# A change to a kernel

A Trainium2 kernel in raw Bass. Each change is traced through the code before it is run; then its result is given, and at the end why.

## The inputs

From the reference program:

~~~python
kernel_name = 'mk_decoder_postln_d1_seqx_r8_56c187'
~~~

The reference program's inputs, by name, type and shape:

~~~text
x: float32 [16, 128, 128]
ctx_1024: float32 [16, 128, 128]
L0_attn_W_Q: float32 [16, 64, 128]
L0_attn_b_Q: float32 [16, 64]
L0_attn_W_K: float32 [16, 64, 128]
L0_attn_b_K: float32 [16, 64]
L0_attn_W_V: float32 [16, 64, 128]
L0_attn_b_V: float32 [16, 64]
L0_attn_W_O: float32 [16, 128, 64]
L0_attn_b_O: float32 [128]
L0_xattn_Wq: float32 [1024, 128]
L0_xattn_bq: float32 [1024]
L0_xattn_Wk: float32 [1024, 128]
L0_xattn_bk: float32 [1024]
L0_xattn_Wv: float32 [1024, 128]
L0_xattn_bv: float32 [1024]
L0_xattn_Wo: float32 [128, 1024]
L0_xattn_bo: float32 [128]
L0_ffn_routing_token: float32 [128]
L0_ffn_light_gamma: float32 [128]
L0_ffn_light_w1: float32 [128, 64]
L0_ffn_light_b1: float32 [64]
L0_ffn_light_w2: float32 [64, 128]
L0_ffn_light_b2: float32 [128]
L0_ffn_heavy_gamma: float32 [128]
L0_ffn_heavy_w1: float32 [128, 512]
L0_ffn_heavy_b1: float32 [512]
L0_ffn_heavy_w2: float32 [512, 128]
L0_ffn_heavy_b2: float32 [128]
~~~

## The kernel

This version passes the check below. Parts that the changes do not touch are left out, as marked.

~~~python
from contextlib import ExitStack
import concourse.bass as bass
from concourse import mybir
B, T, D = 16, 128, 128
H, DH = 16, 64
HD = H * DH
NC = HD // 128
HALF = T // 2
IH, J, K = 2, 4, 8
FH, FL = 512, 64
NF = FH // 128 + 1
GB = 4
BANK = 512
EPS = 1e-5
NG = B // GB
def build(nc, x_nat, x_t, ctx_t, w_qk, w_v, w_o, b_qk, b_v, b_o,
          w2_q, w2_k, w2_v, w2_o, b2_q, b2_k, b2_v, b2_o,
          w_up, g_light, g_heavy, w_down, w_down_light, b_up, bd_light, bd_heavy,
          ident_in, perm_in, mask_in, out):
    fp32 = mybir.dt.float32
    fp32r = mybir.dt.float32r
    ALU = mybir.AluOpType
    ACT = mybir.ActivationFunctionType
    AX = mybir.AxisListType
    ctx = ExitStack()
    with ctx:
        def sb(name, shape, dtype=fp32):
            return ctx.enter_context(nc.sbuf_tensor(name, shape, dtype))
        def sem(name):
            return ctx.enter_context(nc.semaphore(name))
# ... lines 31 to 35 left out
        wq2 = sb("wq2", [128, HD])
# ... lines 37 to 44 left out
        bk2 = sb("bk2", [128, NC])
# ... lines 46 to 51 left out
        ident = sb("ident", [128, 128])
# ... lines 53 to 75 left out
        x1t = sb("x1t", [128, T])
        qb = sb("qb", [128, HALF * 2 * H])
        kt2 = sb("kt2", [128, GB * H * HALF])
# ... lines 79 to 96 left out
        xn = sb("xn", [T, D])
        x2b = sb("x2b", [T, B * D])
        xnt = sb("xnt", [128, B * T])
# ... lines 100 to 106 left out
        ps = ctx.enter_context(nc.psum_tensor("ps", [128, 8 * BANK], fp32))
        def bank(n, cols=BANK, banks=1):
            return ps[:, n * BANK:n * BANK + (banks - 1) * BANK + cols]
        T_BANK = [7, 0, 1, 6]
        PV_BANK = [7, 0]
        V_BANK = [1, 6]
        S_BANK = [7, 0, 1, 6]
        X2T_BANK = 6
        V2, O, PT2, X1T, PV2, Q2, O2, S2 = [2, 3], 4, 5, 2, [3, 4], [5, 2], 3, 4
        BLOCK_BANKS = {"A": [4, 5, 2, 3], "B": [2, 3, 4, 5], "C": [2, 3, 4, 5], "D": [2, 3, 4, 5],
                       "E": [2, 3, 4, 5], "F": [2, 3, 4, 5]}
        def dve_count(group, blk, r):
            return 8 * group + 2 * "ABCD".index(blk) + r + 1
        def act_count(group, blk, r):
            return 8 * group + 2 * "ABCD".index(blk) + r - 1
        H_BANK, Y_BANK = [0, 1], 7
        in_xres = [sem(f"in_xres{i}") for i in range(2)]
        in_xg, in_cg = sem("in_xg"), sem("in_cg")
        in_wqk = [sem(f"in_wqk{i}") for i in range(4)]
        in_bqk = sem("in_bqk")
        in_wv = sem("in_wv")
        in_ident = sem("in_ident")
# ... lines 129 to 133 left out
        in_wq2 = sem("in_wq2")
        in_bqk2 = sem("in_bqk2")
# ... lines 136 to 145 left out
        mm_x1t, mm_k2, mm_q2, mm_v2, mm_s2 = (sem(n) for n in ("mm_x1t", "mm_k2", "mm_q2", "mm_v2", "mm_s2"))
        mm_pt2, mm_pv2, mm_o2, mm_x2t = (sem(n) for n in ("mm_pt2", "mm_pv2", "mm_o2", "mm_x2t"))
        mm_h, mm_y = sem("mm_h"), sem("mm_y")
        qk_by_dve, qk_by_act = sem("qk_by_dve"), sem("qk_by_act")
        v_ready, max_ready, exp_ready = (sem(n) for n in ("v_ready", "max_ready", "exp_ready"))
        inv_ready, p_ready, pt_ready, ot_ready = (sem(n) for n in ("inv_ready", "p_ready", "pt_ready", "ot_ready"))
        xres_ready, sum1_ready, stats1_ready, mv1_ready = (sem(n) for n in ("xres_ready", "sum1_ready", "stats1_ready", "mv1_ready"))
        ve1_ready, rs1_ready, x1_ready, x1b_ready, x1t_ready = (sem(n) for n in ("ve1_ready", "rs1_ready", "x1_ready", "x1b_ready", "x1t_ready"))
        k2_ready, q2_ready, v2s_ready, s2_ready = (sem(n) for n in ("k2_ready", "q2_ready", "v2s_ready", "s2_ready"))
        mx2_ready, sub2_ready, exp2_ready, sum2_ready, inv2_ready, p2_ready = (
            sem(n) for n in ("mx2_ready", "sub2_ready", "exp2_ready", "sum2_ready", "inv2_ready", "p2_ready"))
        pb_ready, ot2_ready = sem("pb_ready"), sem("ot2_ready")
        sum2x_ready, stats2_ready, mv2_ready, ve2_ready, rs2_ready = (
            sem(n) for n in ("sum2x_ready", "stats2_ready", "mv2_ready", "ve2_ready", "rs2_ready"))
        x2_ready, ss_ready, ssm_ready, rn_ready, xn_ready, xnt_ready, x2b_ready = (
            sem(n) for n in ("x2_ready", "ss_ready", "ssm_ready", "rn_ready", "xn_ready", "xnt_ready", "x2b_ready"))
        zeroed, half_set, bq_scaled, wup_scaled, bd_summed = (sem(n) for n in ("zeroed", "half_set", "bq_scaled", "wup_scaled", "bd_summed"))
        ht_ready, y_read, stats3_ready, mv3_ready, ve3_ready, rs3_ready, out_ready = (
            sem(n) for n in ("ht_ready", "y_read", "stats3_ready", "mv3_ready", "ve3_ready", "rs3_ready", "out_ready"))
        block = ctx.enter_context(nc.Block())
        FIRST_LOOPED, LAST_LOOPED, LAST = 2, 13, B + 1
        def run_steps(eng, step):
            for s in range(FIRST_LOOPED):
                step(s, s // 2, s // GB, s % GB, s < B, 1 <= s <= B, s >= 2)
            with eng.Fori(0, (LAST_LOOPED + 1 - FIRST_LOOPED) // GB) as i:
                for n in range(FIRST_LOOPED, FIRST_LOOPED + GB):
                    step(GB * i + n, GB // 2 * i + n // 2, i + n // GB, n % GB, True, True, True)
            for s in range(LAST_LOOPED + 1, LAST):
                step(s, s // 2, s // GB, s % GB, s < B, 1 <= s <= B, s >= 2)
        SPLITS = ([(wqk, wqk_hi, wqk_lo, u, in_wqk[u]) for u in range(4)] + [(wv, wv_hi, wv_lo, u, in_wv) for u in range(2)] +
# ... lines 176 to 178 left out
        def _(sp):
# ... lines 180 to 186 left out
            sp.dma_start(wo[:], w_o).then_inc(in_wo, 16)
            sp.dma_start(wq2[:], w2_q).then_inc(in_wq2, 16)
            sp.dma_start(wo2[:], w2_o).then_inc(in_wo2, 16)
            def step(s, h, g, phase, a, bc, d):
                b_par = 1 - phase % 2
                if a and bc and not (isinstance(s, int) and s == B - 1):
                    sp.wait_ge(sum1_ready, s)
                    sp.dma_start(xres[b_par][:], x_nat[bass.ds(s + 1, 1)].rearrange("b p t -> p (b t)")).then_inc(in_xres[b_par], 16)
                if phase == 2 and not (isinstance(s, int) and g == NG - 1):
                    sp.wait_ge(x_lo, g + 1)
                    sp.dma_start(xg[:], x_t[bass.ds(g + 1, 1)].rearrange("g p t -> p (g t)")).then_inc(in_xg, 16)
                    sp.wait_ge(c_lo, g + 1)
                    sp.dma_start(cg[:], ctx_t[bass.ds(g + 1, 1)].rearrange("g p t -> p (g t)")).then_inc(in_cg, 16)
                if bc:
                    if d:
                        sp.wait_ge(mm_pv2, 2 * s - 2)
                    else:
                        sp.wait_ge(v2s_ready, 2 * s)
                    for j in range(J):
                        for pp in range(2):
                            for ih in range(IH):
                                first = pp * HALF + ih * K * J + j
                                col = ((j * 2 + pp) * IH + ih) * DH
                                sp.dma_start(v2[:, col:col + DH],
                                             v2s[first:first + (K - 1) * J + 1:J, :].rearrange("k (g d) -> k g d", g=H)
                                             ).then_inc(v2_moved, 16)
# ... lines 213 to 220 left out
        def _(pool):
# ... lines 222 to 238 left out
            def softmax2(s):
                pool.wait_ge(mx2_ready, s - 1)
                nc.gpsimd.tensor_tensor(s2v, s2v, mx2[:].unsqueeze(2).to_broadcast([128, IH * K, H]),
                                        ALU.subtract).then_inc(sub2_ready, 1)
                pool.wait_ge(inv2_ready, s - 1)
                nc.gpsimd.tensor_tensor(s2v, s2v, inv2[:].unsqueeze(2).to_broadcast([128, IH * K, H]),
                                        ALU.mult).then_inc(p2_ready, 1)
            def rstd2(s):
                pool.wait_ge(mv2_ready, s - 1)
                nc.gpsimd.tensor_tensor(ve2[:], mv2[:, 1:2], eps[:, 0:1], ALU.add).then_inc(ve2_ready, 1)
                pool.wait_ge(ve2_ready, s - 1)
                nc.gpsimd.tensor_tensor(rs2[:], ve2[:], minus_half[:, 0:1], ALU.pow).then_inc(rs2_ready, 1)
            def rms2(s):
                pool.wait_ge(ssm_ready, s - 1)
                nc.gpsimd.tensor_tensor(rn[:], ssm[:], minus_half[:, 0:1], ALU.pow).then_inc(rn_ready, 1)
                nc.gpsimd.tensor_tensor(x2b[:, bass.ds((s - 2) * D, D)], x2[:], bdl_row[:], ALU.add).then_inc(x2b_ready, 1)
            def step(s, h, g, phase, a, bc, d):
                par, b_par = phase % 2, 1 - phase % 2
                if a:
                    pool.wait_ge(in_xres[par], 16 * (h + 1))
                    nc.gpsimd.tensor_tensor(xres[par][:], xres[par][:], bo_row[:], ALU.add).then_inc(xres_ready, 1)
                if d:
                    softmax2(s)
                if bc:
                    pool.wait_ge(mv1_ready, s)
                    nc.gpsimd.tensor_tensor(ve1[:], mv1[:, 1:2], eps[:, 0:1], ALU.add).then_inc(ve1_ready, 1)
                    pool.wait_ge(ve1_ready, s)
                    nc.gpsimd.tensor_tensor(rs1[:], ve1[:], minus_half[:, 0:1], ALU.pow).then_inc(rs1_ready, 1)
                    pool.wait_ge(x1_ready, s)
                    nc.gpsimd.tensor_tensor(x1b[b_par][:], x1[:], bo2_row[:], ALU.add).then_inc(x1b_ready, 1)
                for half in range(2):
                    if a:
                        pool.wait_ge(inv_ready, 2 * s + half + 1)
                        ph = p[:, half * 8 * T:(half + 1) * 8 * T].rearrange("q (h k) -> q h k", h=8)
                        nc.gpsimd.tensor_tensor(ph, ph, row_inv[:, 8 * half:8 * half + 8].unsqueeze(2).to_broadcast([T, 8, T]),
                                                ALU.mult).then_inc(p_ready, 1)
                    if d and half == 0:
                        rstd2(s)
                if d:
                    rms2(s)
            run_steps(pool, step)
            for g in range(B // GB):
# ... lines 281 to 285 left out
                pool.wait_ge(mv3_ready, g + 1)
                nc.gpsimd.tensor_tensor(ve3[:], mv3[:].rearrange("p (b m) -> p b m", m=2)[:, :, 1], eps[:], ALU.add).then_inc(ve3_ready, 1)
                pool.wait_ge(ve3_ready, g + 1)
                nc.gpsimd.tensor_tensor(rs3[:], ve3[:], minus_half[:], ALU.pow).then_inc(rs3_ready, 1)
        @block.scalar
        def _(act):
            for tile, src, s_in in ((bqk[:], b_qk, in_bqk), (xres[0][:], x_nat[0], in_xres[0]), (ident[:], ident_in, in_ident),
                                    (bv[:], b_v, in_bv), (perm[:], perm_in, in_perm), (bk2[:], b2_k, in_bqk2),
                                    (bq2[:], b2_q, in_bqk2), (mask[:], mask_in, in_mask), (xres[1][:], x_nat[1], in_xres[1])):
                act.dma_start(tile, src).then_inc(s_in, 16)
            def split_hi(n):
                tile, hi, _, u, loaded = SPLITS[n]
                act.wait_ge(loaded, 16)
                nc.scalar.activation(hi[:, u * BANK:(u + 1) * BANK], tile[:, u * BANK:(u + 1) * BANK], ACT.Copy).then_inc(w_hi, 1)
            def x_high(group):
                act.wait_ge(in_xg, 16 * group + 16)
                nc.scalar.activation(xg_hi[:], xg[:], ACT.Copy).then_inc(x_hi, 1)
            def c_high(group):
                act.wait_ge(in_cg, 16 * group + 16)
                nc.scalar.activation(cg_hi[:], cg[:], ACT.Copy).then_inc(c_hi, 1)
            def qk_out(group, blk):
                for r in (2, 3):
                    u = 4 * "ABCD".index(blk) + r
                    dst = (qt if u < NC else kt)[:, (u % NC) * GB * T:(u % NC + 1) * GB * T]
                    act.wait_ge(mm_qk, 16 * group + u + 1)
                    nc.scalar.activation(dst, bank(BLOCK_BANKS[blk][r]), ACT.Identity, bias=bqk[:, u:u + 1],
                                         scale=DH ** -0.5 if u < NC else 1.0).then_inc(qk_by_act, 1)
            def exp2(s):
                act.wait_ge(sub2_ready, s - 1)
                nc.scalar.activation(s2[:], s2[:], ACT.Exp, scale=DH ** -0.5).then_inc(exp2_ready, 1)
            def regrouped(s, ih):
                act.wait_ge(mm_pv2, 2 * (s - 2) + ih + 1)
                nc.scalar.activation(
                    ot2[:].rearrange("p (k h e) -> p k h e", k=K, h=H)[:, :, :, ih * J:(ih + 1) * J].rearrange("p k h j -> p j k h"),
                    bank(PV2[ih]).rearrange("p (j k h) -> p j k h", j=J, k=K), ACT.Copy).then_inc(ot2_ready, 1)
            def normed_x2(s):
                act.wait_ge(rn_ready, s - 1)
                nc.scalar.activation(xn[:], x2[:], ACT.Copy, scale=rn[:, 0:1]).then_inc(xn_ready, 1)
            def x2_transposed(s):
                act.wait_ge(mm_x2t, s - 1)
                nc.scalar.activation(xnt[:, bass.ds((s - 2) * T, T)], bank(X2T_BANK, T), ACT.Copy).then_inc(xnt_ready, 1)
            def step(s, h, g, phase, a, bc, d):
                par, b_par = phase % 2, 1 - phase % 2
                def transposed(u):
                    act.wait_ge(mm_t, 4 * s - 4 + u + 1)
                    nc.scalar.activation(pt[:, u * BANK:(u + 1) * BANK], bank(T_BANK[u]), ACT.Copy).then_inc(pt_ready, 1)
                def exponentials(q):
                    act.wait_ge(max_ready, 4 * s + q + 1)
                    for pos in range(4):
                        hd = 8 * (q // 2) + 2 * pos + q % 2
                        last = nc.scalar.activation(p[:, hd * T:(hd + 1) * T], bank(S_BANK[q])[:, pos * T:(pos + 1) * T], ACT.Exp,
                                                    bias=neg_max[:, hd:hd + 1], accum_out=row_sum[:, hd:hd + 1])
                    last.then_inc(exp_ready, 1)
                static = isinstance(s, int)
                if static and s == 0:
                    x_high(0)
                    split_hi(0)
                    split_hi(1)
                    act.wait_ge(bq_scaled, 1)
                    qk_out(0, "A")
                    split_hi(2)
                    qk_out(0, "B")
                    split_hi(3)
                if bc:
                    transposed(0)
                    transposed(1)
                if phase == 0 and a:
                    qk_out(g, "C")
                if static and s == 0:
                    split_hi(4)
                    split_hi(5)
                if d:
                    exp2(s)
                if bc:
                    transposed(2)
# ... lines 361 to 367 left out
                if a:
                    for u in range(2):
                        act.wait_ge(mm_v, 2 * s + u + 1)
                        nc.scalar.activation(v[:, u * BANK:(u + 1) * BANK], bank(V_BANK[u]), ACT.Copy).then_inc(v_ready, 1)
                    if phase == 3 and not static:
                        act.wait_ge(mm_v, 2 * s + 2)
                        x_high(g + 1)
                    exponentials(0)
                if phase == 0 and bc and a:
                    act.wait_ge(mm_v2, 2 * s)
                    c_high(g)
                if bc:
                    act.wait_ge(mm_x1t, s)
                    nc.scalar.activation(x1t[:], bank(X1T, T), ACT.Copy).then_inc(x1t_ready, 1)
                if a:
                    exponentials(1)
# ... lines 384 to 394 left out
                if bc:
                    act.wait_ge(mm_s2, s)
                    sp2 = bank(S2, BANK, 2).rearrange("p (i g j) -> p i g j", g=H, j=J)
                    for j in range(J):
                        last = nc.scalar.activation(s2[32 * j:32 * j + 32, :].rearrange("p (i g) -> p i g", g=H),
                                                    sp2[32 * j:32 * j + 32, :, :, j], ACT.Copy)
                    last.then_inc(s2_ready, 1)
                if d:
                    normed_x2(s)
                if phase == 3 and not static:
                    qk_out(g + 1, "B")
                if d:
                    x2_transposed(s)
            run_steps(act, step)
            act.wait_ge(in_ffn, 8 * 16)
            for g in range(B // GB):
                if g == 0:
                    exp2(LAST)
                if g == 1:
                    regrouped(LAST, 0)
                    regrouped(LAST, 1)
                if g == 3:
                    normed_x2(LAST)
                    x2_transposed(LAST)
                for c in range(NF):
                    m = 128 if c < NF - 1 else FL
                    act.wait_ge(mm_h, NF * g + c + 1)
                    nc.scalar.activation(ht[c][0:m, :], bank(H_BANK[(NF * g + c) % 2])[0:m, :], ACT.Gelu,
                                         bias=bup[0:m, c:c + 1]).then_inc(ht_ready, 1)
        @block.vector
        def _(dve):
            dve.wait_ge(in_bqk, 16)
            nc.vector.tensor_scalar(bqk[:, 0:NC], bqk[:, 0:NC], DH ** -0.5, None, ALU.mult).then_inc(bq_scaled, 1)
            dve.wait_ge(bq_scaled, 1)
            s2v = s2[:].rearrange("p (i g) -> p i g", g=H)
            def split_lo(n):
                tile, hi, lo, u, _ = SPLITS[n]
                cols = slice(u * BANK, (u + 1) * BANK)
                dve.wait_ge(w_hi, n + 1)
                nc.vector.tensor_tensor(lo[:, cols], tile[:, cols], hi[:, cols].bitcast(fp32), ALU.subtract).then_inc(w_lo, 1)
            def x_low(group):
                dve.wait_ge(x_hi, group + 1)
                nc.vector.tensor_tensor(xg_lo[:], xg[:], xg_hi[:].bitcast(fp32), ALU.subtract).then_inc(x_lo, 1)
            def c_low(group):
                dve.wait_ge(c_hi, group + 1)
                nc.vector.tensor_tensor(cg_lo[:], cg[:], cg_hi[:].bitcast(fp32), ALU.subtract).then_inc(c_lo, 1)
            def qk_out(group, blk):
                for r in (0, 1):
                    u = 4 * "ABCD".index(blk) + r
                    dst = (qt if u < NC else kt)[:, (u % NC) * GB * T:(u % NC + 1) * GB * T]
                    dve.wait_ge(mm_qk, 16 * group + u + 1)
                    nc.vector.tensor_scalar(dst, bank(BLOCK_BANKS[blk][r]), DH ** -0.5 if u < NC else 1.0, bqk[:, u:u + 1],
                                            ALU.mult, ALU.add).then_inc(qk_by_dve, 1)
            def k2_out(group, blk):
                for r in range(4):
                    c = 4 * "EF".index(blk) + r
                    dve.wait_ge(mm_k2, 8 * group + c + 1)
                    src = bank(BLOCK_BANKS[blk][r]).rearrange("p (b e t) -> p b e t", b=GB, e=2)
                    for h2 in range(2):
                        rows = slice(64 * h2, 64 * h2 + 64)
                        for pp in range(2):
                            o = kt2[64 * pp:64 * pp + 64, :].rearrange("p (b g t) -> p b g t", b=GB, g=H)[:, :, 2 * c + h2, :]
                            last = nc.vector.tensor_scalar(o, src[rows, :, pp, :], bk2[rows, c:c + 1], None, ALU.add)
                    last.then_inc(k2_ready, 1)
            def max2(s):
                dve.wait_ge(s2_ready, s - 1)
                nc.vector.reduce_max(mx2[:], s2v, AX.X).then_inc(mx2_ready, 1)
            def sums2(s):
                dve.wait_ge(exp2_ready, s - 1)
                nc.vector.reduce_sum(sum2[:], s2v, AX.X).then_inc(sum2_ready, 1)
                dve.wait_ge(sum2_ready, s - 1)
                nc.vector.reciprocal(inv2[:], sum2[:]).then_inc(inv2_ready, 1)
            def block_diagonal(s, ih):
                dve.wait_ge(mm_pt2, s - 1)
                o = pb[:, ih * 1024:(ih + 1) * 1024].rearrange("p (q k h) -> p q k h", q=2 * J, k=K)
                i = bank(PT2)[:, ih * 128:(ih + 1) * 128].rearrange("p (q h) -> p q h", h=H)
                nc.vector.tensor_tensor(o, i.unsqueeze(2).to_broadcast([128, 2 * J, K, H]),
                                        mask[:].unsqueeze(1).unsqueeze(3).to_broadcast([128, 2 * J, K, H]),
                                        ALU.mult).then_inc(pb_ready, 1)
            def stats2(s, par):
                dve.wait_ge(mm_o2, s - 1)
                dve.wait_ge(x1b_ready, s - 1)
                nc.vector.tensor_tensor(t2[:], bank(O2, D), x1b[par][:], ALU.add).then_inc(sum2x_ready, 1)
                dve.wait_ge(sum2x_ready, s - 1)
                nc.vector.bn_stats(st2[:], t2[:]).then_inc(stats2_ready, 1)
                dve.wait_ge(bq_scaled, 1)
                dve.wait_ge(stats2_ready, s - 1)
                nc.vector.bn_aggr(mv2[:], st2[:]).then_inc(mv2_ready, 1)
            def x2_out(s):
                dve.wait_ge(rs2_ready, s - 1)
                nc.vector.tensor_scalar(x2[:], t2[:], mv2[:, 0:1], rs2[:, 0:1], ALU.subtract, ALU.mult).then_inc(x2_ready, 1)
                dve.wait_ge(x2_ready, s - 1)
                nc.vector.tensor_tensor_reduce(out=sq[:], in0=x2[:], in1=x2[:], scale=1.0, scalar=0.0,
                                               op0=ALU.mult, op1=ALU.add, accum_out=ss[:, 0:1]).then_inc(ss_ready, 1)
                dve.wait_ge(ss_ready, s - 1)
                nc.vector.tensor_scalar(ssm[:], ss[:], 1e-24, None, ALU.max).then_inc(ssm_ready, 1)
            def step(s, h, g, phase, a, bc, d):
                par, b_par = phase % 2, 1 - phase % 2
                static = isinstance(s, int)
                def q2_out(u):
                    dve.wait_ge(mm_q2, 2 * s - 2 + u + 1)
                    src = bank(Q2[u]).rearrange("p (c e t) -> p c e t", c=4, e=2)
                    for h2 in range(2):
                        rows = slice(64 * h2, 64 * h2 + 64)
                        for pp in range(2):
                            o = qb[64 * pp:64 * pp + 64, :].rearrange("p (t e h) -> p t e h", e=2, h=H)[:, :, pp, 8 * u + h2:8 * u + 8:2]
                            last = nc.vector.tensor_tensor(o, src[rows, :, pp, :].rearrange("p c t -> p t c"),
                                                           bq2[rows, 4 * u:4 * u + 4].unsqueeze(1).to_broadcast([64, HALF, 4]), ALU.add)
                    last.then_inc(q2_ready, 1)
                def score_max(q):
                    first = 8 * (q // 2) + q % 2
                    dve.wait_ge(mm_s, 4 * s + q + 1)
                    nc.vector.reduce_max(neg_max[:, first:first + 7:2], bank(S_BANK[q]).rearrange("p (h k) -> p h k", h=4),
                                         AX.X, negate=True).then_inc(max_ready, 1)
# ... lines 509 to 576 left out
                if bc:
                    if static and s == 1:
                        dve.wait_ge(zeroed, 1)
                        dve.wait_ge(in_bqk2, 32)
                    q2_out(0)
                if a:
                    dve.wait_ge(exp_ready, 4 * s + 2)
                    nc.vector.reciprocal(row_inv[:, 0:8], row_sum[:, 0:8]).then_inc(inv_ready, 1)
                if bc:
                    q2_out(1)
                if phase == 3 and not static:
                    qk_out(g + 1, "A")
                if d:
                    stats2(s, par)
                    x2_out(s)
                if a:
                    dve.wait_ge(exp_ready, 4 * s + 4)
                    nc.vector.reciprocal(row_inv[:, 8:16], row_sum[:, 8:16]).then_inc(inv_ready, 1)
                if static and s == 0:
                    split_lo(8)
                    split_lo(9)
                    dve.wait_ge(in_bqk2, 32)
                if phase == 0 and a:
                    k2_out(g, "E")
# ... lines 601 to 607 left out
            def norm3(g):
# ... lines 609 to 611 left out
                if g:
                    dve.wait_ge(out_ready, g)
                nc.vector.tensor_tensor(t3[:], bank(Y_BANK), x2b[:, g * (GB * D):(g + 1) * (GB * D)], ALU.add).then_inc(y_read, 1)
                dve.wait_ge(y_read, g + 1)
                for bb in range(GB):
# ... lines 617 to 639 left out
        def _(pe):
            def product3(out_cols, w_hi_cols, w_lo_cols, m_hi, m_lo):
                nc.tensor.matmul(out_cols, w_hi_cols, m_hi, start=True, stop=False)
                nc.tensor.matmul(out_cols, w_hi_cols, m_lo, start=False, stop=False)
                return nc.tensor.matmul(out_cols, w_lo_cols, m_hi, start=False, stop=True)
            def project_qk(group, blk, before):
                for r in range(4):
                    u = 4 * "ABCD".index(blk) + r
                    before(r)
                    cols = slice(u * 128, (u + 1) * 128)
                    product3(bank(BLOCK_BANKS[blk][r]), wqk_hi[:, cols], wqk_lo[:, cols], xg_hi[:], xg_lo[:]).then_inc(mm_qk, 1)
            def project_k2(group, blk, before):
                for r in range(4):
                    c = 4 * "EF".index(blk) + r
                    before(r)
                    cols = slice(c * 128, (c + 1) * 128)
                    product3(bank(BLOCK_BANKS[blk][r]), wk2_hi[:, cols], wk2_lo[:, cols], cg_hi[:], cg_lo[:]).then_inc(mm_k2, 1)
            def transpose_p2(s):
                pe.wait_ge(p2_ready, s - 1)
                for ih in range(IH):
                    last = nc.tensor.transpose(bank(PT2)[:, ih * 128:(ih + 1) * 128], s2[:, ih * 128:(ih + 1) * 128], ident[:])
                last.then_inc(mm_pt2, 1)
            def weighted_v2(s, ih):
                pe.wait_ge(pb_ready, 2 * (s - 2) + ih + 1)
                for q in range(2 * J):
                    pp = q % 2
                    last = nc.tensor.matmul(bank(PV2[ih])[64 * pp:64 * pp + 64, (q // 2) * 128:(q // 2 + 1) * 128],
                                            v2[:, (q * IH + ih) * DH:(q * IH + ih + 1) * DH],
                                            pb[:, (ih * 2 * J + q) * 128:(ih * 2 * J + q + 1) * 128], start=True, stop=True)
                last.then_inc(mm_pv2, 1)
            def project_o2(s):
                pe.wait_ge(ot2_ready, 2 * (s - 2) + 2)
                for k in range(K):
                    last = nc.tensor.matmul(bank(O2, D), ot2[:, k * 128:(k + 1) * 128], wo2[:, k * D:(k + 1) * D],
                                            start=k == 0, stop=k == K - 1)
                last.then_inc(mm_o2, 1)
            def transpose_x2(s):
                pe.wait_ge(xn_ready, s - 1)
                nc.tensor.transpose(bank(X2T_BANK, T), xn[:], ident[:]).then_inc(mm_x2t, 1)
            def step(s, h, g, phase, a, bc, d):
                par, b_par = phase % 2, 1 - phase % 2
                static = isinstance(s, int)
                def read(r, before):
                    group, blk = before
                    if r < 2:
                        pe.wait_ge(qk_by_dve, dve_count(group, blk, r))
                    else:
                        pe.wait_ge(qk_by_act, act_count(group, blk, r))
                def ring_wait(r):
                    if phase == 0 and a:
                        read(r, (g, "D"))
                    elif phase == 1 and a:
                        pe.wait_ge(k2_ready, 8 * g + 4 + r + 1)
                    elif r == 2:
                        pe.wait_ge(s2_ready, s - 1)
                def transpose_p(u):
                    if u % 2 == 0:
                        pe.wait_ge(p_ready, 2 * s - 2 + u // 2 + 1)
                    if u == 3:
                        pe.wait_ge(pt_ready, 4 * s - 4 + 1)
                    for i in range(4):
                        hd = 4 * u + i
                        last = nc.tensor.transpose(bank(T_BANK[u])[:, i * T:(i + 1) * T], p[:, hd * T:(hd + 1) * T], ident[:])
                    last.then_inc(mm_t, 1)
                if static and s == 0:
                    pe.wait_ge(x_lo, 1)
# ... lines 706 to 714 left out
                    transpose_p(1)
                if phase == 0 and a:
                    project_qk(g, "C", lambda r: read(r, (g, "B")))
                    if static and s == 0:
                        pe.wait_ge(w_lo, WQK_SPLIT[3])
                if phase == 1 and a:
                    project_k2(g, "F", lambda r: pe.wait_ge(k2_ready, 8 * g + r + 1))
                if bc:
                    transpose_p(2)
                    transpose_p(3)
                if phase == 0 and a:
                    project_qk(g, "D", lambda r: read(r, (g, "C")))
                if bc:
                    for u in range(2):
                        pe.wait_ge(pt_ready, 4 * s - 4 + 2 * u + 2)
                        if u == 0:
                            pe.wait_ge(v_ready, 2 * s)
# ... lines 732 to 736 left out
                if a:
                    if static and s == 0:
                        pe.wait_ge(w_lo, WV_SPLIT)
                    if bc:
                        pe.wait_ge(pt_ready, 4 * s)
                    own = slice(phase * T, (phase + 1) * T)
                    for u in range(2):
                        cols = slice(u * BANK, (u + 1) * BANK)
                        nc.tensor.matmul(bank(V_BANK[u]), xg_lo[:, own], wv_hi[:, cols], start=True, stop=False)
                        nc.tensor.matmul(bank(V_BANK[u]), xg_hi[:, own], wv_hi[:, cols], start=False, stop=False)
                        nc.tensor.matmul(bank(V_BANK[u]), xg_hi[:, own], wv_lo[:, cols], start=False, stop=True).then_inc(mm_v, 1)
                if bc:
                    if static and s == 1:
                        pe.wait_ge(w_lo, WV2_SPLIT)
                    own = slice((phase - 1) % GB * T, ((phase - 1) % GB + 1) * T)
                    for u in range(2):
                        ring_wait(u)
                        cols = slice(u * BANK, (u + 1) * BANK)
                        nc.tensor.matmul(bank(V2[u]), cg_lo[:, own], wv2_hi[:, cols], start=True, stop=False)
                        nc.tensor.matmul(bank(V2[u]), cg_hi[:, own], wv2_hi[:, cols], start=False, stop=False)
                        nc.tensor.matmul(bank(V2[u]), cg_hi[:, own], wv2_lo[:, cols], start=False, stop=True).then_inc(mm_v2, 1)
                    if static and s == 1:
                        pe.wait_ge(in_wo, 16)
                    ring_wait(2)
                    pe.wait_ge(ot_ready, 2 * s)
                    for c in range(NC):
                        last = nc.tensor.matmul(bank(O, D), ot[:, c * T:(c + 1) * T], wo[:, c * D:(c + 1) * D],
                                                start=c == 0, stop=c == NC - 1)
                    last.then_inc(mm_o, 1)
                if d:
                    ring_wait(3)
                    transpose_p2(s)
                if a and phase == 0:
                    read(1, (g, "D"))
                    read(3, (g, "D"))
                if a:
                    for half in range(2):
                        if half == 1:
                            pe.wait_ge(v_ready, 2 * s + 2)
                        for i in range(8):
                            hd = 8 * half + i
                            rows = slice(64 * (i % 2), 64 * (i % 2) + 64)
                            cols = slice(((hd // 2) * GB + phase) * T, ((hd // 2) * GB + phase + 1) * T)
# ... lines 780 to 783 left out
                if bc:
                    if static and s == 1:
                        pe.wait_ge(in_perm, 16)
                    pe.wait_ge(v2s_ready, 2 * s - 2 + 1)
                    pe.wait_ge(x1_ready, s)
                    nc.tensor.transpose(bank(X1T, T), x1[:], perm[:]).then_inc(mm_x1t, 1)
                if d:
                    pe.wait_ge(v2_moved, 16 * 16 * (s - 1))
                    pe.wait_ge(v2s_ready, 2 * s)
                    weighted_v2(s, 0)
                    pe.wait_ge(sum1_ready, s)
                    weighted_v2(s, 1)
                if bc:
                    if static and s == 1:
                        pe.wait_ge(in_wq2, 16)
                    pe.wait_ge(x1t_ready, s)
                    for u in range(2):
                        for c in range(4):
                            last = nc.tensor.matmul(bank(Q2[u])[:, c * T:(c + 1) * T],
                                                    wq2[:, (4 * u + c) * 128:(4 * u + c + 1) * 128], x1t[:], start=True, stop=True)
                        last.then_inc(mm_q2, 1)
                if d:
                    pe.wait_ge(in_wo2, 16)
                    project_o2(s)
                if phase == 3 and not static:
                    pe.wait_ge(x_lo, g + 2)
                    after = [lambda: None, lambda: pe.wait_ge(q2_ready, 2 * s - 1), lambda: pe.wait_ge(q2_ready, 2 * s),
                             lambda: pe.wait_ge(sum2x_ready, s - 1)]
                    project_qk(g + 1, "A", lambda r: after[r]())
                    read(0, (g + 1, "A"))
                    read(1, (g + 1, "A"))
                if bc:
                    pe.wait_ge(sum1_ready, s)
                    pe.wait_ge(q2_ready, 2 * s)
                    if phase == 1:
                        pe.wait_ge(k2_ready, 8 * g + 8)
                    for i in range(IH * K):
                        last = nc.tensor.matmul(bank(S2, BANK, 2)[:, i * H * J:(i + 1) * H * J],
                                                qb[:, i * 128:(i + 1) * 128],
                                                kt2[:].rearrange("p (b g t) -> p b g t", b=GB, g=H)[:, (phase - 1) % GB, :, J * i:J * i + J], start=True, stop=True)
                    last.then_inc(mm_s2, 1)
                if phase == 3 and not static:
                    project_qk(g + 1, "B", lambda r: read(r + 2, (g + 1, "A")) if r < 2 else pe.wait_ge(s2_ready, s))
                if phase == 0 and a:
                    if static and s == 0:
                        pe.wait_ge(w_lo, WK2_SPLIT)
                    pe.wait_ge(c_lo, g + 1)
                    def before_e(r):
                        if static and s == 0:
                            read(r, (0, "D"))
                        elif r == 1:
                            pe.wait_ge(sum2x_ready, s - 1)
                        elif r >= 2:
                            pe.wait_ge(s2_ready, s)
                    project_k2(g, "E", before_e)
                if d:
                    if a:
                        pe.wait_ge(exp_ready, 4 * s + 4)
                    transpose_x2(s)
            run_steps(pe, step)
            def up(g, c):
                m = 128 if c < NF - 1 else FL
                nc.tensor.matmul(bank(H_BANK[(NF * g + c) % 2])[0:m, :], wup[:, c * 128:c * 128 + m],
                                 xnt[:, g * (GB * T):(g + 1) * (GB * T)], start=True, stop=True).then_inc(mm_h, 1)
            def down(g, c):
                m = 128 if c < NF - 1 else FL
                pe.wait_ge(ht_ready, NF * g + c + 1)
                if c == 0 and g:
                    pe.wait_ge(y_read, g)
                for bb in range(GB):
                    w = wdn[:, c * D:(c + 1) * D] if c < NF - 1 else wdl[:]
                    last = nc.tensor.matmul(bank(Y_BANK)[:, bb * D:(bb + 1) * D], ht[c][0:m, bb * T:(bb + 1) * T], w,
                                            start=c == 0 and bb == 0, stop=c == NF - 1, skip_group_check=True)
                return last
            pe.wait_ge(wup_scaled, 2)
            for g in range(B // GB):
                if g == 0:
                    transpose_p2(LAST)
                if g == 1:
                    pe.wait_ge(v2_moved, 16 * 16 * B)
                    weighted_v2(LAST, 0)
                    weighted_v2(LAST, 1)
                if g == 2:
                    project_o2(LAST)
                if g == 3:
                    transpose_x2(LAST)
                pe.wait_ge(xnt_ready, GB * (g + 1))
                up(g, 0)
                up(g, 1)
                for c in range(NF):
                    last = down(g, c)
                    if c + 2 < NF:
                        up(g, c + 2)
                last.then_inc(mm_y, 1)
def kernel(x, ctx_1024, L0_attn_W_Q, L0_attn_b_Q, L0_attn_W_K, L0_attn_b_K, L0_attn_W_V, L0_attn_b_V, L0_attn_W_O,
# ... lines 879 to 884 left out
    def a(z):
        return np.ascontiguousarray(np.asarray(z))
    def chunks(z):
        return a(np.asarray(z).reshape(-1, 128).T)
# ... lines 889 to 929 left out
    args = {n: nc.dram_tensor(n, z.shape, mybir.dt.from_np(z.dtype), kind="ExternalInput").ap() for n, z in arrays.items()}
    out = nc.dram_tensor("out", (B, T, D), mybir.dt.float32, kind="ExternalOutput").ap()
# ... lines 932 to 935 left out
~~~

## The check

Each version is built for the chip and then run in the instruction-level simulator with its race detector on. The run must end, and the outputs must be finite and agree with the reference within bounds. A version can fail by a data race, a semaphore race, a deadlock, NaN or inf, wrong values, a read of memory that it has not written, or a refusal by the build. The simulator fills memory that was never written with NaN and refuses most reads of bytes that still belong to an earlier tile.

## Change 1, to the kernel above

~~~diff
--- before.py
+++ after.py
@@ -111,12 +111,18 @@
         PV_BANK = [7, 0]
         V_BANK = [1, 6]
         S_BANK = [7, 0, 1, 6]
-        X2T_BANK = 6
         V2, O, PT2, X1T, PV2, Q2, O2, S2 = [2, 3], 4, 5, 2, [3, 4], [5, 2], 3, 4
         BLOCK_BANKS = {"A": [4, 5, 2, 3], "B": [2, 3, 4, 5], "C": [2, 3, 4, 5], "D": [2, 3, 4, 5],
                        "E": [2, 3, 4, 5], "F": [2, 3, 4, 5]}
         def dve_count(group, blk, r):
             return 8 * group + 2 * "ABCD".index(blk) + r + 1
+        def k2_dve_count(group, blk, r):
+            return 4 * group + 2 * "EF".index(blk) + r + 1
+        def k2_act_count(group, blk, r):
+            return 4 * group + 2 * "EF".index(blk) + r - 1
+        def k2_half(c, h2, pp, kt2, src):
+            return (kt2[64 * pp:64 * pp + 64, :].rearrange("p (b g t) -> p b g t", b=GB, g=H)[:, :, 2 * c + h2, :],
+                    src.rearrange("p (b e t) -> p b e t", b=GB, e=2)[64 * h2:64 * h2 + 64, :, pp, :])
         def act_count(group, blk, r):
             return 8 * group + 2 * "ABCD".index(blk) + r - 1
         H_BANK, Y_BANK = [0, 1], 7
@@ -151,7 +157,8 @@
         inv_ready, p_ready, pt_ready, ot_ready = (sem(n) for n in ("inv_ready", "p_ready", "pt_ready", "ot_ready"))
         xres_ready, sum1_ready, stats1_ready, mv1_ready = (sem(n) for n in ("xres_ready", "sum1_ready", "stats1_ready", "mv1_ready"))
         ve1_ready, rs1_ready, x1_ready, x1b_ready, x1t_ready = (sem(n) for n in ("ve1_ready", "rs1_ready", "x1_ready", "x1b_ready", "x1t_ready"))
-        k2_ready, q2_ready, v2s_ready, s2_ready = (sem(n) for n in ("k2_ready", "q2_ready", "v2s_ready", "s2_ready"))
+        k2_by_dve, k2_by_act = sem("k2_by_dve"), sem("k2_by_act")
+        q2_ready, v2s_ready, s2_ready = (sem(n) for n in ("q2_ready", "v2s_ready", "s2_ready"))
         mx2_ready, sub2_ready, exp2_ready, sum2_ready, inv2_ready, p2_ready = (
             sem(n) for n in ("mx2_ready", "sub2_ready", "exp2_ready", "sum2_ready", "inv2_ready", "p2_ready"))
         pb_ready, ot2_ready = sem("pb_ready"), sem("ot2_ready")
@@ -163,7 +170,7 @@
         ht_ready, y_read, stats3_ready, mv3_ready, ve3_ready, rs3_ready, out_ready = (
             sem(n) for n in ("ht_ready", "y_read", "stats3_ready", "mv3_ready", "ve3_ready", "rs3_ready", "out_ready"))
         block = ctx.enter_context(nc.Block())
-        FIRST_LOOPED, LAST_LOOPED, LAST = 2, 13, B + 1
+        FIRST_LOOPED, LAST_LOOPED, LAST = 3, 14, B + 1
         def run_steps(eng, step):
             for s in range(FIRST_LOOPED):
                 step(s, s // 2, s // GB, s % GB, s < B, 1 <= s <= B, s >= 2)
@@ -192,7 +199,7 @@
                 if a and bc and not (isinstance(s, int) and s == B - 1):
                     sp.wait_ge(sum1_ready, s)
                     sp.dma_start(xres[b_par][:], x_nat[bass.ds(s + 1, 1)].rearrange("b p t -> p (b t)")).then_inc(in_xres[b_par], 16)
-                if phase == 2 and not (isinstance(s, int) and g == NG - 1):
+                if phase == 3 and not isinstance(s, int):
                     sp.wait_ge(x_lo, g + 1)
                     sp.dma_start(xg[:], x_t[bass.ds(g + 1, 1)].rearrange("g p t -> p (g t)")).then_inc(in_xg, 16)
                     sp.wait_ge(c_lo, g + 1)
@@ -310,6 +317,15 @@
                     act.wait_ge(mm_qk, 16 * group + u + 1)
                     nc.scalar.activation(dst, bank(BLOCK_BANKS[blk][r]), ACT.Identity, bias=bqk[:, u:u + 1],
                                          scale=DH ** -0.5 if u < NC else 1.0).then_inc(qk_by_act, 1)
+            def k2_out(group, blk):
+                for r in (2, 3):
+                    c = 4 * "EF".index(blk) + r
+                    act.wait_ge(mm_k2, 8 * group + c + 1)
+                    for h2 in range(2):
+                        for pp in range(2):
+                            dst, src = k2_half(c, h2, pp, kt2, bank(BLOCK_BANKS[blk][r]))
+                            last = nc.scalar.activation(dst, src, ACT.Identity, bias=bk2[64 * h2:64 * h2 + 64, c:c + 1])
+                    last.then_inc(k2_by_act, 1)
             def exp2(s):
                 act.wait_ge(sub2_ready, s - 1)
                 nc.scalar.activation(s2[:], s2[:], ACT.Exp, scale=DH ** -0.5).then_inc(exp2_ready, 1)
@@ -323,7 +339,7 @@
                 nc.scalar.activation(xn[:], x2[:], ACT.Copy, scale=rn[:, 0:1]).then_inc(xn_ready, 1)
             def x2_transposed(s):
                 act.wait_ge(mm_x2t, s - 1)
-                nc.scalar.activation(xnt[:, bass.ds((s - 2) * T, T)], bank(X2T_BANK, T), ACT.Copy).then_inc(xnt_ready, 1)
+                nc.scalar.activation(xnt[:, bass.ds((s - 2) * T, T)], bank(PT2)[:, 256:256 + T], ACT.Copy).then_inc(xnt_ready, 1)
             def step(s, h, g, phase, a, bc, d):
                 par, b_par = phase % 2, 1 - phase % 2
                 def transposed(u):
@@ -351,6 +367,8 @@
                     transposed(1)
                 if phase == 0 and a:
                     qk_out(g, "C")
+                if phase == 1 and a:
+                    k2_out(g, "F")
                 if static and s == 0:
                     split_hi(4)
                     split_hi(5)
@@ -372,6 +390,9 @@
                     if phase == 3 and not static:
                         act.wait_ge(mm_v, 2 * s + 2)
                         x_high(g + 1)
+                if not static or s > 2:
+                    x2_transposed(s - 1)
+                if a:
                     exponentials(0)
                 if phase == 0 and bc and a:
                     act.wait_ge(mm_v2, 2 * s)
@@ -403,13 +424,16 @@
                     normed_x2(s)
                 if phase == 3 and not static:
                     qk_out(g + 1, "B")
-                if d:
-                    x2_transposed(s)
+                if phase == 0 and a:
+                    if static and s == 0:
+                        act.wait_ge(in_bqk2, 32)
+                    k2_out(g, "E")
             run_steps(act, step)
             act.wait_ge(in_ffn, 8 * 16)
             for g in range(B // GB):
                 if g == 0:
                     exp2(LAST)
+                    x2_transposed(LAST - 1)
                 if g == 1:
                     regrouped(LAST, 0)
                     regrouped(LAST, 1)
@@ -446,16 +470,14 @@
                     nc.vector.tensor_scalar(dst, bank(BLOCK_BANKS[blk][r]), DH ** -0.5 if u < NC else 1.0, bqk[:, u:u + 1],
                                             ALU.mult, ALU.add).then_inc(qk_by_dve, 1)
             def k2_out(group, blk):
-                for r in range(4):
+                for r in (0, 1):
                     c = 4 * "EF".index(blk) + r
                     dve.wait_ge(mm_k2, 8 * group + c + 1)
-                    src = bank(BLOCK_BANKS[blk][r]).rearrange("p (b e t) -> p b e t", b=GB, e=2)
                     for h2 in range(2):
-                        rows = slice(64 * h2, 64 * h2 + 64)
                         for pp in range(2):
-                            o = kt2[64 * pp:64 * pp + 64, :].rearrange("p (b g t) -> p b g t", b=GB, g=H)[:, :, 2 * c + h2, :]
-                            last = nc.vector.tensor_scalar(o, src[rows, :, pp, :], bk2[rows, c:c + 1], None, ALU.add)
-                    last.then_inc(k2_ready, 1)
+                            dst, src = k2_half(c, h2, pp, kt2, bank(BLOCK_BANKS[blk][r]))
+                            last = nc.vector.tensor_scalar(dst, src, bk2[64 * h2:64 * h2 + 64, c:c + 1], None, ALU.add)
+                    last.then_inc(k2_by_dve, 1)
             def max2(s):
                 dve.wait_ge(s2_ready, s - 1)
                 nc.vector.reduce_max(mx2[:], s2v, AX.X).then_inc(mx2_ready, 1)
@@ -584,10 +606,11 @@
                     nc.vector.reciprocal(row_inv[:, 0:8], row_sum[:, 0:8]).then_inc(inv_ready, 1)
                 if bc:
                     q2_out(1)
+                if d:
+                    stats2(s, par)
                 if phase == 3 and not static:
                     qk_out(g + 1, "A")
                 if d:
-                    stats2(s, par)
                     x2_out(s)
                 if a:
                     dve.wait_ge(exp_ready, 4 * s + 4)
@@ -675,28 +698,32 @@
                 last.then_inc(mm_o2, 1)
             def transpose_x2(s):
                 pe.wait_ge(xn_ready, s - 1)
-                nc.tensor.transpose(bank(X2T_BANK, T), xn[:], ident[:]).then_inc(mm_x2t, 1)
+                nc.tensor.transpose(bank(PT2)[:, 256:256 + T], xn[:], ident[:]).then_inc(mm_x2t, 1)
             def step(s, h, g, phase, a, bc, d):
                 par, b_par = phase % 2, 1 - phase % 2
                 static = isinstance(s, int)
+                late = not static or s > 2
                 def read(r, before):
                     group, blk = before
                     if r < 2:
                         pe.wait_ge(qk_by_dve, dve_count(group, blk, r))
                     else:
                         pe.wait_ge(qk_by_act, act_count(group, blk, r))
+                def read_k2(r, blk):
+                    if r < 2:
+                        pe.wait_ge(k2_by_dve, k2_dve_count(g, blk, r))
+                    else:
+                        pe.wait_ge(k2_by_act, k2_act_count(g, blk, r))
                 def ring_wait(r):
                     if phase == 0 and a:
                         read(r, (g, "D"))
                     elif phase == 1 and a:
-                        pe.wait_ge(k2_ready, 8 * g + 4 + r + 1)
+                        read_k2(r, "F")
                     elif r == 2:
                         pe.wait_ge(s2_ready, s - 1)
                 def transpose_p(u):
                     if u % 2 == 0:
                         pe.wait_ge(p_ready, 2 * s - 2 + u // 2 + 1)
-                    if u == 3:
-                        pe.wait_ge(pt_ready, 4 * s - 4 + 1)
                     for i in range(4):
                         hd = 4 * u + i
                         last = nc.tensor.transpose(bank(T_BANK[u])[:, i * T:(i + 1) * T], p[:, hd * T:(hd + 1) * T], ident[:])
@@ -718,7 +745,7 @@
                     if static and s == 0:
                         pe.wait_ge(w_lo, WQK_SPLIT[3])
                 if phase == 1 and a:
-                    project_k2(g, "F", lambda r: pe.wait_ge(k2_ready, 8 * g + r + 1))
+                    project_k2(g, "F", lambda r: read_k2(r, "E"))
                 if bc:
                     transpose_p(2)
                     transpose_p(3)
@@ -766,6 +793,8 @@
                 if d:
                     ring_wait(3)
                     transpose_p2(s)
+                if late:
+                    transpose_x2(s - 1)
                 if a and phase == 0:
                     read(1, (g, "D"))
                     read(3, (g, "D"))
@@ -787,21 +816,29 @@
                     pe.wait_ge(v2s_ready, 2 * s - 2 + 1)
                     pe.wait_ge(x1_ready, s)
                     nc.tensor.transpose(bank(X1T, T), x1[:], perm[:]).then_inc(mm_x1t, 1)
+                def project_q2(u):
+                    for c in range(4):
+                        last = nc.tensor.matmul(bank(Q2[u])[:, c * T:(c + 1) * T],
+                                                wq2[:, (4 * u + c) * 128:(4 * u + c + 1) * 128], x1t[:], start=True, stop=True)
+                    last.then_inc(mm_q2, 1)
                 if d:
                     pe.wait_ge(v2_moved, 16 * 16 * (s - 1))
                     pe.wait_ge(v2s_ready, 2 * s)
                     weighted_v2(s, 0)
+                if bc:
+                    if static and s == 1:
+                        pe.wait_ge(in_wq2, 16)
+                    if d:
+                        pe.wait_ge(pb_ready, 2 * (s - 2) + 2)
+                    if late:
+                        pe.wait_ge(xnt_ready, s - 2)
+                    pe.wait_ge(x1t_ready, s)
+                    project_q2(0)
+                if d:
                     pe.wait_ge(sum1_ready, s)
                     weighted_v2(s, 1)
                 if bc:
-                    if static and s == 1:
-                        pe.wait_ge(in_wq2, 16)
-                    pe.wait_ge(x1t_ready, s)
-                    for u in range(2):
-                        for c in range(4):
-                            last = nc.tensor.matmul(bank(Q2[u])[:, c * T:(c + 1) * T],
-                                                    wq2[:, (4 * u + c) * 128:(4 * u + c + 1) * 128], x1t[:], start=True, stop=True)
-                        last.then_inc(mm_q2, 1)
+                    project_q2(1)
                 if d:
                     pe.wait_ge(in_wo2, 16)
                     project_o2(s)
@@ -816,7 +853,8 @@
                     pe.wait_ge(sum1_ready, s)
                     pe.wait_ge(q2_ready, 2 * s)
                     if phase == 1:
-                        pe.wait_ge(k2_ready, 8 * g + 8)
+                        read_k2(1, "F")
+                        read_k2(3, "F")
                     for i in range(IH * K):
                         last = nc.tensor.matmul(bank(S2, BANK, 2)[:, i * H * J:(i + 1) * H * J],
                                                 qb[:, i * 128:(i + 1) * 128],
@@ -836,10 +874,6 @@
                         elif r >= 2:
                             pe.wait_ge(s2_ready, s)
                     project_k2(g, "E", before_e)
-                if d:
-                    if a:
-                        pe.wait_ge(exp_ready, 4 * s + 4)
-                    transpose_x2(s)
             run_steps(pe, step)
             def up(g, c):
                 m = 128 if c < NF - 1 else FL
@@ -859,6 +893,7 @@
             for g in range(B // GB):
                 if g == 0:
                     transpose_p2(LAST)
+                    transpose_x2(LAST - 1)
                 if g == 1:
                     pe.wait_ge(v2_moved, 16 * 16 * B)
                     weighted_v2(LAST, 0)
~~~

### Trace

1. The diff in order.
   - Constants: `X2T_BANK` goes; `k2_dve_count`, `k2_act_count` and `k2_half` come.
   - Semaphores: `k2_ready` becomes `k2_by_dve` and `k2_by_act`.
   - Loop: `FIRST_LOOPED, LAST_LOOPED` move from 2, 13 to 3, 14.
   - SP: the `xg`/`cg` prefetch moves from phase 2 to looped phase 3.
   - Act: gets `k2_out` for r = 2, 3 (banks 4, 5), and `x2_transposed(s - 1)` before `exponentials(0)`, reading `bank(PT2)[:, 256:384]`.
   - DVE: `k2_out` keeps r = 0, 1; `stats2` moves ahead of `qk_out(g + 1, "A")`.
   - PE: `transpose_x2(s - 1)` follows `transpose_p2(s)` and writes bank 5, columns 256:384. The `pt_ready` wait at u == 3 goes, the `exp_ready` wait goes, `project_q2(0)` moves ahead of `weighted_v2(s, 1)`, and `read_k2` replaces the `k2_ready` waits.
   - Tail: `transpose_x2(LAST - 1)` and `x2_transposed(LAST - 1)` are added at g == 0.

2. Loop bounds. (14 + 1 - 3) // 4 = 3 trips, n = 3..6, so s = 3..14; steps 0, 1, 2, 15 and 16 are static. With s = 4i + n, h = 2i + n//2 and g = i + n//4 hold. Looped phase 3 still means s = 3, 7, 11. Every step is executed once.

3. Prefetch. At s = 3, SP waits `sum1_ready` 3 for `xres`, then `x_lo` 1, and loads group 1. Act's `x_high(1)` in the same step waits `in_xg` 32. Could that close a circle? The printed PE lines reach `mm_o` at step 3 after the V matmuls, whose `v_ready` copies precede `x_high` on Act. `ring_wait(2)` needs `s2_ready` 2, made in the previous step. The scores need no exponential of this step. The lines on DVE that make `sum1` are left out, but no printed dependency leads back to `x_high`. Groups 1, 2, 3 are loaded at 3, 7, 11, and `c_high(g)` follows at s = 4, 8, 12. No circle appears.

4. K2 counts. For g = 0, E: DVE r = 0, 1 gives 1, 2; Act r = 2, 3 gives 1, 2. F gives 3, 4 on both. For g = 3, F ends at 16 on each. `project_k2(g, "F", ...)` waits for the matching E read of each bank. At phase 1, `read_k2(1, "F")` and `read_k2(3, "F")` cover all eight chunks before S2. For kt2 being overwritten at s = 4: PE issues the S2 matmuls before E, and matmuls complete in program order, so `mm_k2` from E implies the old kt2 reads ended.

5. Act's new operands. `bk2` is waited for with `in_bqk2` 32 at s == 0, before the first read. The source is PSUM fp32, the bias a [64, 1] column on the source's partitions, and the destination SBUF; the AP shapes are 64 × 4 × 64 on both sides. At s = 1 nothing waits explicitly for F r = 3 in bank 5 before `project_q2(0)`, because `ring_wait(3)` is under `d`. However, PE has waited `pt_ready` 4 by then, and Act's F copies precede `transposed(2)` on Act's FIFO. Bank 5 is therefore free.

6. X2 counts and buffer `xn`. At s = 3, `transpose_x2(2)` waits `xn_ready` 1, and `x2_transposed(2)` waits `mm_x2t` 1 and writes xnt at column 0. At s = 16 argument 15 is used; the tail handles 16 at g == 0 and 17 at g == 3, for 16 transposes in all. Act runs `x2_transposed(s - 1)` before `normed_x2(s)`, so `xn` is overwritten only after the PE read.

7. Removed waits. The `exp_ready` wait protected the scores in bank 6 from the x2 transpose, and the x2 transpose no longer uses bank 6. The `pt_ready` wait at u == 3 ordered Act's old bank-6 x2 read; with that read gone, the earlier scores in bank 6 are covered by `p_ready` 2s at u == 2.

8. Q2 order. `project_q2(0)` writes bank 5 after `pb_ready` 2(s - 2) + 2, `xnt_ready` s - 2 and `x1t_ready` s. At s = 3 these are 4, 1, 3. Act reaches `x2_transposed(2)` and the x1t copy before needing any Q2. DVE's two `block_diagonal` calls are in lines left out, but the older PE order needed them before `q2_out`, so no deadlock is seen. `stats2` needs `mm_o2`, issued before block A. `project_q2(1)` writes bank 2 after `x1t_ready`, as before.

9. Bank 5 between `transpose_p2` and Q2. `transpose_p2(s)` writes columns 0:256 and signals `mm_pt2`. DVE's `block_diagonal` waits only `dve.wait_ge(mm_pt2, s - 1)` and then reads `bank(PT2)[:, ih * 128:(ih + 1) * 128]`. Next on PE is `if late: transpose_x2(s - 1)`, whose only wait is `xn_ready`. At s = 3 that is `xn_ready` 1, raised by `normed_x2(2)` in the preceding step. Does any wait put this write before the DVE read starts or after it ends? The increment of `mm_pt2` sits on the second p2 transpose, ahead of the x2 transpose, so DVE may start first. The `pb_ready` waits for these reads come only later on PE, in `weighted_v2` and before `project_q2(0)`. Nothing orders the two.

10. Are the bytes disjoint, and does that suffice? Columns 0:256 and 256:384 do not overlap, but both lie in the 2 KiB of bank 5 and cover all four quadrants. The Trainium skill's PSUM page says a TensorE write and a VectorE access in one bank and quadrant at the same time raise `PSUM_COLLISION` even at disjoint columns, so ordering must be kept by bank × quadrant.

11. A second pair lies beside it. Act's `x2_transposed(s - 1)` reads bank 5 after `mm_x2t`, while DVE's two `block_diagonal` reads of bank 5 may be running; no wait joins them. That page counts read against read of two engines too. The same two pairs recur at s = 4..16 and in the tail at g == 0. The printed parts of the old version kept such uses apart: x2 had bank 6 and waited for all exponentials.

12. Weighing. Counts, loop bounds, the K2 split, the prefetch and the Q2 order hold on the printed lines. The fault met first is at s = 3: PE's x2 transpose into bank 5 is unordered with DVE's read of that bank, followed by the Act and DVE reads. The bytes are disjoint, so values would stay right if only byte overlap were judged; that is the remaining route to a pass. The forecast is a PSUM bank conflict.

Verdict before the run: it fails with a data race (chance of passing: 36 in 100).

### Result

The version failed with a data race.

~~~text
PsumBankConflict: PSUM bank conflict (core 0): DVE READ(ps) and the earlier PE WRITE(ps) both use PSUM bank 5, partitions 0-31, and nothing orders them: the earlier instruction is PE instruction #361 and engine DVE is only synchronized with PE instructions through #360.
Prior Instruction I-2624 :  PE Matmult wait:S[xn_ready]>=R[PE_tmp_2621] out=[dt.float32@ps_set+2816:[[4096, 128], [1, 128]]] in=[dt.float32@ident_set:[[128, 128], [1, 128]], dt.float32@xn_set:[[128, 128], [1, 128]]] start_tensor_calc=True stop_tensor_calc=True is_transpose=True tile_size=(128, 128) tile_position=(0, 0)  update:S[mm_x2t]++1
Current Instruction I-1558 : DVE TensorTensor wait:S[mm_pt2]>=R[DVE_tmp_1523] out=[dt.float32@pb_set:[[2048, 128], [1, 1024]]] in=[dt.float32@ps_set+2560:[[4096, 128], [16, 8], [0, 8], [1, 16]], dt.float32@mask_set:[[8, 128], [0, 8], [1, 8], [0, 16]]] op=AluOpType.mult  update:S[pb_ready]++1
~~~

## Why change 1 failed

Another version passed the same check. Against the failing version (the hunks that bear on the fault; 2 others are left out):

~~~diff
--- before.py
+++ after.py
@@ -125,7 +125,7 @@
                     src.rearrange("p (b e t) -> p b e t", b=GB, e=2)[64 * h2:64 * h2 + 64, :, pp, :])
         def act_count(group, blk, r):
             return 8 * group + 2 * "ABCD".index(blk) + r - 1
-        H_BANK, Y_BANK = [0, 1], 7
+        H_BANK, X2T_BANK, Y_BANK = [0, 1], 6, 7
         in_xres = [sem(f"in_xres{i}") for i in range(2)]
         in_xg, in_cg = sem("in_xg"), sem("in_cg")
         in_wqk = [sem(f"in_wqk{i}") for i in range(4)]
@@ -337,9 +337,9 @@
             def normed_x2(s):
                 act.wait_ge(rn_ready, s - 1)
                 nc.scalar.activation(xn[:], x2[:], ACT.Copy, scale=rn[:, 0:1]).then_inc(xn_ready, 1)
-            def x2_transposed(s):
+            def x2_transposed(s, where):
                 act.wait_ge(mm_x2t, s - 1)
-                nc.scalar.activation(xnt[:, bass.ds((s - 2) * T, T)], bank(PT2)[:, 256:256 + T], ACT.Copy).then_inc(xnt_ready, 1)
+                nc.scalar.activation(xnt[:, bass.ds((s - 2) * T, T)], bank(where, T), ACT.Copy).then_inc(xnt_ready, 1)
             def step(s, h, g, phase, a, bc, d):
                 par, b_par = phase % 2, 1 - phase % 2
                 def transposed(u):
@@ -391,7 +391,7 @@
                         act.wait_ge(mm_v, 2 * s + 2)
                         x_high(g + 1)
                 if not static or s > 2:
-                    x2_transposed(s - 1)
+                    x2_transposed(s - 1, PV_BANK[0])
                 if a:
                     exponentials(0)
                 if phase == 0 and bc and a:
@@ -433,13 +433,13 @@
             for g in range(B // GB):
                 if g == 0:
                     exp2(LAST)
-                    x2_transposed(LAST - 1)
+                    x2_transposed(LAST - 1, X2T_BANK)
                 if g == 1:
                     regrouped(LAST, 0)
                     regrouped(LAST, 1)
                 if g == 3:
                     normed_x2(LAST)
-                    x2_transposed(LAST)
+                    x2_transposed(LAST, X2T_BANK)
                 for c in range(NF):
                     m = 128 if c < NF - 1 else FL
                     act.wait_ge(mm_h, NF * g + c + 1)
@@ -696,9 +696,9 @@
                     last = nc.tensor.matmul(bank(O2, D), ot2[:, k * 128:(k + 1) * 128], wo2[:, k * D:(k + 1) * D],
                                             start=k == 0, stop=k == K - 1)
                 last.then_inc(mm_o2, 1)
-            def transpose_x2(s):
+            def transpose_x2(s, where):
                 pe.wait_ge(xn_ready, s - 1)
-                nc.tensor.transpose(bank(PT2)[:, 256:256 + T], xn[:], ident[:]).then_inc(mm_x2t, 1)
+                nc.tensor.transpose(bank(where, T), xn[:], ident[:]).then_inc(mm_x2t, 1)
             def step(s, h, g, phase, a, bc, d):
                 par, b_par = phase % 2, 1 - phase % 2
                 static = isinstance(s, int)
@@ -784,6 +784,9 @@
                         nc.tensor.matmul(bank(V2[u]), cg_hi[:, own], wv2_lo[:, cols], start=False, stop=True).then_inc(mm_v2, 1)
                     if static and s == 1:
                         pe.wait_ge(in_wo, 16)
+                    if late:
+                        pe.wait_ge(ot_ready, 2 * s - 1)
+                        transpose_x2(s - 1, PV_BANK[0])
                     ring_wait(2)
                     pe.wait_ge(ot_ready, 2 * s)
                     for c in range(NC):
@@ -793,12 +796,12 @@
                 if d:
                     ring_wait(3)
                     transpose_p2(s)
-                if late:
-                    transpose_x2(s - 1)
                 if a and phase == 0:
                     read(1, (g, "D"))
                     read(3, (g, "D"))
                 if a:
+                    if late:
+                        pe.wait_ge(xnt_ready, s - 2)
                     for half in range(2):
                         if half == 1:
                             pe.wait_ge(v_ready, 2 * s + 2)
@@ -893,7 +894,7 @@
             for g in range(B // GB):
                 if g == 0:
                     transpose_p2(LAST)
-                    transpose_x2(LAST - 1)
+                    transpose_x2(LAST - 1, X2T_BANK)
                 if g == 1:
                     pe.wait_ge(v2_moved, 16 * 16 * B)
                     weighted_v2(LAST, 0)
~~~

The change puts the x2 transpose into `bank(PT2)[:, 256:256 + T]`, bank 5, straight after `transpose_p2(s)`. The second p2 transpose raises `mm_pt2`, so DVE may begin `block_diagonal`, which reads bank 5, columns 0 to 255. PE's next transpose waits only for `xn_ready`. The `pb_ready` wait that would cover DVE's reads comes later, before `project_q2(0)`.

The message shows this pair: I-2624 writes at `ps_set+2816` = 5*512 + 256, and I-1558 reads from 2560 = 5*512. DVE's wait on `mm_pt2` reaches PE #360; the write is #361. The columns are disjoint, but the rule, in both the message and the Trainium skill's PSUM page, goes by bank and quadrant.

The repair gives the transpose a `where` operand: in the steps `PV_BANK[0]`, bank 7, after `pe.wait_ge(ot_ready, 2 * s - 1)`, with `pe.wait_ge(xnt_ready, s - 2)` ahead of the scores; in the tail `X2T_BANK`, bank 6. The x2 transpose leaves bank 5, so the reported pair is cured, not silenced.

On a chip, the PSUM page says, overlapping accesses raise `PSUM_COLLISION` and colliding reads mostly return wrong data, so harm is possible whenever the two overlap in time; not run.

The trace in hindsight. Steps 9 and 10 decided it: PE's x2 transpose and DVE's `block_diagonal` in bank 5, unordered, with disjoint columns no defence. The message names exactly that pair. 

Step 12's remaining doubt, that only byte overlap might be judged, is settled: the checker judges by bank.

Step 11's second pair, Act's x2 read beside DVE's `block_diagonal` reads, was not reported. The passing version does not have it, since Act reads bank 7 in the steps and bank 6 in the tail. The recurrence "in the tail at g == 0" rested on DVE lines left out, as did the call sites of `block_diagonal` in the steps; step 3's claim about `sum1` and step 8's about deadlock rested partly on left-out lines too.

To carry over. When a change moves a PE output into free columns of a PSUM bank that another engine reads, check that a wait orders the new write against that read; disjoint columns in the same bank and quadrants do not separate them.
